# A change to a kernel

A Trainium2 kernel in Tile for eight cores. Each change is traced through the code before it is run; then its result is given, and at the end why.

## The inputs

From the reference program:

~~~python
kernel_name = 'mk_conv_attn_hybrid_d2_conv_nchw768_r2_1fb899'
~~~

The reference program's inputs, by name, type and shape, before any split over the cores:

~~~text
x: bfloat16 [8, 384, 32, 32]
L0_conv_conv_w: bfloat16 [384, 412]
L0_conv_conv_b: bfloat16 [384]
L1_attn_Wq: bfloat16 [384, 384]
L1_attn_Wk: bfloat16 [384, 384]
L1_attn_Wv: bfloat16 [384, 384]
L1_attn_Wo: bfloat16 [384, 384]
L1_attn_bo: bfloat16 [384]
L1_ffn_in_weight: bfloat16 [1536, 384]
L1_ffn_in_bias: bfloat16 [1536]
L1_ffn_out_weight: bfloat16 [1536, 384]
~~~

## The kernel

This version passes the check below. Lines that stand in the diff are not repeated here, as marked.

~~~python
from contextlib import ExitStack
from concourse import mybir
import concourse.bass as bass
from concourse.libnrt import (
    PhysicalAddress,
    get_dma_mask_from_physical,
    logical_to_physical_core_id,
)
BF = mybir.dt.bfloat16
F32 = mybir.dt.float32
ALU = mybir.AluOpType
AF = mybir.ActivationFunctionType
AX = mybir.AxisListType
ET = mybir.EngineType
N = 1024
C = 384
NH = 12
HID = 1536
SCALE = 32 ** (-0.5)
QW = 256
SENDS = [(0, 512), (512, 256), (768, 256)]
def input_shard_spec():
    return {"x": (("core_a", "core_b", "hbm"), None, None, None)}
def _ap(view, offset, dims):
    return bass.AP(view.tensor, view.offset + offset, [list(view.ap[0])] + dims)
def kernel(tc, ins, outs):
    nc = tc.nc
    out = outs[0]
    pid = nc.sync.partition_id()
    x = ins["x"].rearrange("o (j p) h w -> (o p) j (h w)", p=128)
    V, S, G, PE, SP = nc.vector, nc.scalar, nc.gpsimd, nc.tensor, nc.sync
    with (
        tc.sbuf_pool(name="const", bufs=1) as cp,
        tc.sbuf_pool(name="acts", bufs=1) as ap_,
        tc.sbuf_pool(name="work", bufs=2) as wp,
        tc.sbuf_pool(name="pT", bufs=8) as pp,
        tc.psum_pool(name="ring", bufs=3) as rp,
        tc.psum_pool(name="acc", bufs=1) as accp,
        ExitStack() as es,
    ):
        def ring(dt=F32, name="ring"):
            return rp.tile([128, 2, 512 if dt == F32 else 1024], dt, name=name, tag="ring")
        def bank(tag, dt=F32):
            return accp.tile([128, 512 if dt == F32 else 1024], dt, name=tag, tag=tag)
# ... lines 45 to 78 stand in the diff
        G.affine_select(out=gindT[:], in_=gindT[:], pattern=[[-1, C]], compare_op=ALU.is_ge,
                        fill=0.0, base=11, channel_multiplier=12)
        mean_w = cp.tile([128, 128], BF, name="mean_w")
        G.memset(mean_w[:], 1.0 / C)
        ones_w = cp.tile([128, 128], BF, name="ones_w")
        G.memset(ones_w[:], 1.0)
        mask = cp.tile([128, 32], BF, name="mask")
        maskf = cp.tile([128, 32], F32, name="maskf")
        G.memset(maskf[:], 0.0)
        for q in range(4):
            G.affine_select(out=maskf[:], in_=maskf[:], pattern=[[-1, 32]], compare_op=ALU.not_equal,
                            fill=1.0, base=-32 * q, channel_multiplier=1)
        G.tensor_copy(out=mask[:], in_=maskf[:])
        fpad = scr.tile([128, 3, 38, 38], BF, name="fpad")
        G.memset(fpad[:, :, 0:3, :], 0.0)
        G.memset(fpad[:, :, 35:38, :], 0.0)
        G.memset(fpad[:, :, 3:35, 0:3], 0.0)
        G.memset(fpad[:, :, 3:35, 35:38], 0.0)
# ... lines 97 to 134 stand in the diff
        V.scalar_tensor_tensor(out=ab[:, 1:2], in0=gs[:, 0:1], scalar=-1.0, in1=ab[:, 0:1], op0=ALU.mult, op1=ALU.mult)
        pg2 = bank("pvden")
        for j in range(3):
# ... lines 138 to 165 stand in the diff
                for j in range(3):
                    for q in range(4):
                        r = 4 * (b0 + b2) + q
                        PE.matmul(pgm[32 * q:32 * q + 32, b2, 0:266], lhsT=fpad[:, j, 3 + r, 3:35],
# ... lines 170 to 192 stand in the diff
        iv = invf[0:1, :]
        for fam, (off, step) in enumerate(((-99, 33), (-96, 32), (-93, 31), (-3, 1))):
            SP.dma_start(out=invs[7 * fam:7 * fam + 7, :],
                         in_=bass.AP(iv.tensor, iv.offset + 104 + off, [list(iv.ap[0]), [step, 7], [1, N]]))
        wo_nat = cp.tile([128, 3, C], BF, name="Wo_nat")
        SP.dma_start(out=wo_nat[:], in_=ins["L1_attn_Wo"].rearrange("(m p) c -> p m c", p=128))
        win_nat = cp.tile([128, 12, C], BF, name="win_nat")
# ... lines 200 to 252 stand in the diff
        def ln_rstd(dst, mu):
            S.activation(out=mu[:], in_=mu[:], func=AF.Ln)
            S.activation(out=dst, in_=mu[:], func=AF.Exp, scale=-0.5)
        def sq_act(o, i):
            S.activation(out=o, in_=i, func=AF.Square)
        def sq_dve(o, i):
            V.tensor_copy(out=o, in_=i)
            V.tensor_mul(out=o, in0=o, in1=o)
        rstd = ap_.tile([128, N], BF, name="rstd")
        qT = ap_.tile([128, 3, N], BF, name="qT")
        kT = ap_.tile([128, 3, N], BF, name="kT")
        vv = ap_.tile([128, 8, C], BF, name="vv")
        rT = wp.tile([128, 8], F32, name="rT")
        def proj_qk(dst, nm, m, hh, ps):
            hs = slice(hh * 512, (hh + 1) * 512)
# ... lines 268 to 305 stand in the diff
        def scores(c, g, kp):
            units = []
            for hp in range(2):
                units.append(ring(F32, "s"))
            for k2 in range(2):
                kb = 2 * kp + k2
                for h in range(4):
                    PE.matmul(units[h // 2][:, h % 2, k2 * QW:(k2 + 1) * QW],
                              lhsT=kT[32 * h:32 * h + 32, g, kb * 128:(kb + 1) * 128],
                              rhs=qT[32 * h:32 * h + 32, g, c * QW:(c + 1) * QW], start=True, stop=True,
                              tile_position=(32 * h, 0))
            return units
        def exps(units):
            pts = []
            for u in units:
                pt = pp.tile([128, 2, 2, QW], BF, name="pt", tag="pt")
                S.activation(out=pt[:].rearrange("p h k q -> p h (k q)"), in_=u[:], func=AF.Exp, scale=SCALE)
                pts.append(pt)
            return pts
        def pvden(acc, g, kp, pts):
            for k2 in range(2):
                kb = 2 * kp + k2
                for h in range(4):
                    PE.matmul(acc[32 * h:32 * h + 32, 0:QW], lhsT=vv[:, kb, (4 * g + h) * 32:(4 * g + h + 1) * 32],
                              rhs=pts[h // 2][:, h % 2, k2, :], start=(kb == 0), stop=False, tile_position=(0, 32 * h))
# ... lines 331 to 347 stand in the diff
                js = (0, 1) if half == 0 else (2,)
                for j in js:
                    for m in range(3):
                        PE.transpose(pt[:, (j % 2) * C + m * 128:(j % 2) * C + (m + 1) * 128],
                                     src[:, m, j * 128:(j + 1) * 128], ident[:])
                V.tensor_copy(out=dst[:, js[0]:js[0] + len(js), :],
                              in_=pt[:, 0:len(js) * C].rearrange("p (j c) -> p j c", j=len(js)))
                yield
        def fill_weights():
            yield from fill_transpose(WoT, wo_nat)
            for g4 in range(4):
                for m in range(3 * g4, 3 * g4 + 3):
                    junk = wp.tile([128, C], BF, name="junk", tag="junk")
                    rs = wp.tile([128, 1], F32, name="rs", tag="rs")
                    V.tensor_scalar(out=junk[:], in0=win_nat[:, m, :], scalar1=-1.0 / C, scalar2=None, op0=ALU.mult, op1=ALU.add, accum_out=rs[:])
                    G.tensor_scalar(out=win_nat[:, m, :], in0=win_nat[:, m, :], scalar1=rs[:], scalar2=1.0, op0=ALU.add, op1=ALU.mult)
                yield
            for g4 in range(4):
                yield from fill_transpose(winT[:, :, g4 * C:(g4 + 1) * C], win_nat[:, 3 * g4:3 * g4 + 3, :])
        def where(c):
            for i, (s0, w) in enumerate(SENDS):
                if s0 <= c * QW < s0 + w:
                    return i, slice(c * QW - s0, (c + 1) * QW - s0)
        def fill_pre(c):
            qs = slice(c * QW, (c + 1) * QW)
            ci, cs = where(c)
            po = None
            for m in range(3):
                if m != 1:
                    po = bank("fb")
                o = po[:, (m % 2) * QW:(m % 2 + 1) * QW]
                for j in range(3):
                    PE.matmul(o, lhsT=WoT[:, j, m * 128:(m + 1) * 128], rhs=o_sb[:, j, qs], start=(j == 0), stop=(j == 2))
                V.scalar_tensor_tensor(out=t2[:, m, qs], in0=o, scalar=biasT[:, 3 + m:4 + m], in1=t[:, m, qs],
                                       op0=ALU.add, op1=ALU.add)
                if m:
                    yield
# ... lines 385 to 391 stand in the diff
            ln_rstd(r2[:], mu)
            V.tensor_mul(out=n2[:, :, qs], in0=t2[:, :, qs], in1=_ap(r2[:], 0, [[0, 3], [1, QW]]))
            yield
            h_ = hid[ci]
            for k2 in range(6):
                ph = bank("fb")
                for i in range(2):
                    k = 2 * k2 + i
                    for j in range(3):
                        PE.matmul(ph[:, i * QW:(i + 1) * QW], lhsT=winT[:, j, k * 128:(k + 1) * 128], rhs=n2[:, j, qs],
                                  start=(j == 0), stop=(j == 2))
                for i in range(2):
                    k = 2 * k2 + i
                    V.tensor_scalar(out=h_[:, k, cs], in0=ph[:, i * QW:(i + 1) * QW], scalar1=biasT[:, 6 + k:7 + k],
                                    scalar2=None, op0=ALU.add)
                yield
        def fill_out(ci):
            s0, w = SENDS[ci]
            h_ = hid[ci]
            S.activation(out=h_[:], in_=h_[:], func=AF.Gelu)
            yield
            for m in range(3):
                py = bank("fb")
# ... lines 415 to 421 stand in the diff
            return logical_to_physical_core_id(arm.logical - arm.logical % 8 + r, arm.node_id_4, trn_type="TRN2")
        def send(cc, ci):
            s0, w = SENDS[ci]
            for arm in tc.SwitchCoreId([ET.Pool], n=128):
                r = arm.logical % 8
                dst = phys(arm, 0)
                if r:
                    pa = PhysicalAddress.from_phys(dst)
                    cc.remote_dma(recv[ci][:, r - 1], yt[ci][:], remote_sem=cc.sems[ci], pid=pa.pnc,
                                  routing_id=pa.rid, dma_engine_mask=get_dma_mask_from_physical(phys(arm, r), dst))
                else:
                    tot = sum(bin(get_dma_mask_from_physical(phys(arm, q), dst)).count("1") for q in range(1, 8))
                    cc.wait_entry_barrier(synchronizes=[recv[0][:]])
                    cc.wait_inc(cc.sems[ci], tot, acquire=[recv[ci][:]])
            with tc.If(pid == 0):
# ... lines 437 to 479 stand in the diff
~~~

## The check

Each version is built for the chip and then run in the instruction-level simulator with its race detector on. The run must end, and the outputs must be finite and agree with the reference within bounds. A version can fail by a data race, a semaphore race, a deadlock, NaN or inf, wrong values, a read of memory that it has not written, or a refusal by the build. The simulator fills memory that was never written with NaN and refuses most reads of bytes that still belong to an earlier tile. Tile gives a tile its slot at its first write; tiles of one tag take their slots in the order in which the code first writes them, while other ready work may be reordered; a deadlock over slots is found when the kernel is built.

## Change 1, to the kernel above

~~~diff
--- before.py
+++ after.py
@@ -45,34 +45,34 @@
         pro = ExitStack()
         scr = pro.enter_context(tc.sbuf_pool(name="scr", bufs=1))
         S.preload_act_table_set("natural_log_exp_and_others")
-        xs = ap_.tile([128, 3, N], BF, name="xs", tag="xo")
+        xs = scr.tile([128, 3, N], BF, name="xs")
         SP.dma_start(out=xs[:, 0], in_=x[:, 0])
         S.dma_start(out=xs[:, 1], in_=x[:, 1])
         SP.dma_start(out=xs[:, 2], in_=x[:, 2])
-        wc_nat = cp.tile([128, 3, C + 28], BF, name="wc_nat")
+        wc_nat = scr.tile([128, 3, C + 28], BF, name="wc_nat")
         SP.dma_start(out=wc_nat[:], in_=ins["L0_conv_conv_w"].rearrange("(m p) c -> p m c", p=128))
         w_nat = {}
         for nm in ("Wq", "Wk", "Wv"):
-            w_nat[nm] = cp.tile([128, 3, C], BF, name=f"{nm}_nat")
+            w_nat[nm] = scr.tile([128, 3, C], BF, name=f"{nm}_nat")
             SP.dma_start(out=w_nat[nm][:], in_=ins[f"L1_attn_{nm}"].rearrange("(m p) c -> p m c", p=128))
         bias_nat = cp.tile([18, 128], BF, name="bias_nat")
         SP.dma_start(out=bias_nat[0:3], in_=ins["L0_conv_conv_b"].rearrange("(m p) -> m p", p=128))
         SP.dma_start(out=bias_nat[3:6], in_=ins["L1_attn_bo"].rearrange("(m p) -> m p", p=128))
         SP.dma_start(out=bias_nat[6:18], in_=ins["L1_ffn_in_bias"].rearrange("(m p) -> m p", p=128))
-        idf = cp.tile([128, 128], F32, name="idf")
+        idf = scr.tile([128, 128], F32, name="idf")
         G.memset(idf[:], 0.0)
         G.affine_select(out=idf[:], in_=idf[:], pattern=[[-1, 128]], compare_op=ALU.not_equal,
                         fill=1.0, base=0, channel_multiplier=1)
         ident = cp.tile([128, 128], BF, name="ident")
         G.tensor_copy(out=ident[:], in_=idf[:])
-        gind = cp.tile([128, 3, 32], F32, name="gind")
+        gind = scr.tile([128, 3, 32], F32, name="gind")
         G.memset(gind[:], 1.0 / 12)
         for j in range(3):
             G.affine_select(out=gind[:, j], in_=gind[:, j], pattern=[[-12, 32]], compare_op=ALU.is_ge,
                             fill=0.0, base=128 * j, channel_multiplier=1)
             G.affine_select(out=gind[:, j], in_=gind[:, j], pattern=[[12, 32]], compare_op=ALU.is_ge,
                             fill=0.0, base=11 - 128 * j, channel_multiplier=-1)
-        gindT = cp.tile([32, C], F32, name="gindT")
+        gindT = scr.tile([32, C], F32, name="gindT")
         G.memset(gindT[:], 1.0)
         G.affine_select(out=gindT[:], in_=gindT[:], pattern=[[1, C]], compare_op=ALU.is_ge,
                         fill=0.0, base=0, channel_multiplier=-12)
@@ -97,38 +97,53 @@
         invf = scr.tile([28, 104 + N + 104], BF, name="invf")
         G.memset(invf[:, 0:104], 0.0)
         G.memset(invf[:, 104 + N:], 0.0)
-        def transpose_w(dst, src, cpy):
+        def transpose_w_pe(src):
             pt = ring(BF, "ptw")
             for m in range(3):
                 for j in range(3):
                     col = (j % 2) * C + m * 128
                     PE.transpose(pt[:, j // 2, col:col + 128], src[:, m, j * 128:(j + 1) * 128], ident[:])
+            return pt
+        def ptw_a(dst, pt, cpy):
             cpy(out=dst[:, 0:2, :], in_=pt[:, 0, 0:2 * C].rearrange("p (j c) -> p j c", j=2))
+        def ptw_b(dst, pt, cpy):
             cpy(out=dst[:, 2, :], in_=pt[:, 1, 0:C])
         def row_sums(w, m, rs):
             junk = wp.tile([128, C], BF, name="junk", tag="junk")
             S.activation(out=junk[:], in_=w[:, m, :], func=AF.Copy, scale=-1.0 / C, accum_out=rs[:, m:m + 1])
-        st = wp.tile([128, 2, 2, 6], F32, name="st")
+        ms = es.enter_context(tc.manual_schedule(engines={ET.PE, ET.Activation, ET.DVE}))
+        st = wp.tile([128, 3, 2, 6], F32, name="st")
         mv = wp.tile([128, 3, 2], F32, name="mv")
-        for j in range(2):
+        for j in (0, 2):
             for hh in range(2):
                 V.bn_stats(out=st[:, j, hh, :], in_=xs[:, j, hh * 512:(hh + 1) * 512])
             V.bn_aggr(out=mv[:, j, :], in_=st[:, j].rearrange("p a b -> p (a b)"))
         junkx = scr.tile([128, N], BF, name="junkx")
-        S.activation(out=junkx[:], in_=xs[:, 2], func=AF.Square, scale=1.0 / 32, accum_out=mv[:, 2, 1:2])
-        S.activation(out=junkx[:], in_=xs[:, 2], func=AF.Copy, scale=1.0 / 1024, accum_out=mv[:, 2, 0:1])
+        junky = scr.tile([128, N], BF, name="junky")
+        S.activation(out=junkx[:], in_=xs[:, 1], func=AF.Square, scale=1.0 / 32, accum_out=mv[:, 1, 1:2])
+        S.activation(out=junky[:], in_=xs[:, 1], func=AF.Copy, scale=1.0 / 1024, accum_out=mv[:, 1, 0:1])
         sq = wp.tile([128, 2], F32, name="sq")
-        V.tensor_mul(out=sq[:], in0=mv[:, 0:2, 0], in1=mv[:, 0:2, 0])
-        V.tensor_add(out=mv[:, 0:2, 1], in0=mv[:, 0:2, 1], in1=sq[:])
-        wcT = cp.tile([128, 3, C], BF, name="wcT")
-        transpose_w(wcT, wc_nat, S.copy)
+        m02 = mv[:, 0:3:2, :]
+        V.tensor_mul(out=sq[:], in0=m02[:, :, 0], in1=m02[:, :, 0])
+        V.tensor_add(out=m02[:, :, 1], in0=m02[:, :, 1], in1=sq[:])
+        wcT = scr.tile([128, 3, C], BF, name="wcT")
+        ptw = transpose_w_pe(wc_nat)
         pg = bank("fb")
-        for j in range(3):
-            PE.matmul(pg[0:32, 0:2], lhsT=gind[:, j, :], rhs=mv[:, j, :], start=(j == 0), stop=(j == 2))
+        for j in (1, 0, 2):
+            PE.matmul(pg[0:32, 0:2], lhsT=gind[:, j, :], rhs=mv[:, j, :], start=(j == 1), stop=(j == 2))
+        rsum = {}
+        for nm in ("Wq", "Wk", "Wv"):
+            rsum[nm] = cp.tile([128, 3], F32, name=f"rs{nm}")
+        def center_w(nm):
+            for m in range(3):
+                row_sums(w_nat[nm], m, rsum[nm])
+                G.tensor_scalar(out=w_nat[nm][:, m, :], in0=w_nat[nm][:, m, :], scalar1=rsum[nm][:, m:m + 1], scalar2=1.0,
+                                op0=ALU.add, op1=ALU.mult)
         gs = wp.tile([32, 4], F32, name="gs")
         V.tensor_copy(out=gs[:, 0:2], in_=pg[0:32, 0:2])
         V.tensor_mul(out=gs[:, 2:3], in0=gs[:, 0:1], in1=gs[:, 0:1])
         V.scalar_tensor_tensor(out=gs[:, 2:3], in0=gs[:, 1:2], scalar=1e-5, in1=gs[:, 2:3], op0=ALU.add, op1=ALU.subtract)
+        ptw_a(wcT, ptw, S.copy)
         S.activation(out=gs[:, 3:4], in_=gs[:, 2:3], func=AF.Ln)
         ab = wp.tile([32, 2], F32, name="ab")
         S.activation(out=ab[:, 0:1], in_=gs[:, 3:4], func=AF.Exp, scale=-0.5)
@@ -138,28 +153,29 @@
             PE.matmul(pg2[:, 2 * j:2 * j + 2], lhsT=gindT[:, j * 128:(j + 1) * 128], rhs=ab[:], start=True, stop=True)
         abc = wp.tile([128, 3, 2], F32, name="abc")
         V.tensor_copy(out=abc[:], in_=pg2[:, 0:6].rearrange("p (j t) -> p j t", t=2))
+        ptw_b(wcT, ptw, S.copy)
+        biasT = cp.tile([128, 18], F32, name="biasT")
+        pb = bank("fb", BF)
+        PE.transpose(pb[:, 0:18], bias_nat[:], ident[0:18, 0:18])
+        wccT = scr.tile([28, C], BF, name="wccT")
+        pb2 = bank("pvden", BF)
+        for m in range(3):
+            PE.transpose(pb2[0:28, m * 128:(m + 1) * 128], wc_nat[:, m, C:C + 28], ident[:])
+        S.copy(out=biasT[:], in_=pb[:, 0:18])
         f2 = scr.tile([128, 3, N], BF, name="f2")
         fin = fpad[:, :, 3:35, 3:35]
         for j in range(3):
             V.tensor_scalar(out=fin[:, j], in0=xs[:, j].rearrange("p (r c) -> p r c", c=32), scalar1=abc[:, j, 0:1],
                             scalar2=abc[:, j, 1:2], op0=ALU.mult, op1=ALU.add)
         for j in range(3):
-            G.tensor_mul(out=f2[:, j].rearrange("p (r c) -> p r c", c=32), in0=fin[:, j], in1=fin[:, j])
-        rsum = {}
-        for nm in ("Wq", "Wk", "Wv"):
-            rsum[nm] = cp.tile([128, 3], F32, name=f"rs{nm}")
-            for m in range(3):
-                row_sums(w_nat[nm], m, rsum[nm])
-            for m in range(3):
-                G.tensor_scalar(out=w_nat[nm][:, m, :], in0=w_nat[nm][:, m, :], scalar1=rsum[nm][:, m:m + 1], scalar2=1.0,
-                                op0=ALU.add, op1=ALU.mult)
+            S.activation(out=f2[:, j], in_=xs[:, j], func=AF.Square, scale=abc[:, j, 0:1], bias=abc[:, j, 1:2])
         gsb = scr.tile([128, 8, 266], BF, name="gsb")
         dg = scr.tile([128, 8, 28, 32], BF, name="dg")
         t16 = scr.tile([128, 8, 28, 16], BF, name="t16")
         t8 = scr.tile([128, 8, 28, 8], BF, name="t8")
         t4 = scr.tile([128, 8, 28, 4], BF, name="t4")
         mk = mask[:]
-        for bb in range(4):
+        def gram(bb):
             pgm = ring(F32, "pgm")
             b0 = 2 * bb
             for b2 in range(2):
@@ -170,23 +186,30 @@
                                   rhs=fpad[:, j, r:r + 7, :].rearrange("p a b -> p (a b)"),
                                   start=(j == 0), stop=(j == 2), tile_position=(0, 32 * q))
             S.copy(out=gsb[:, b0:b0 + 2, :], in_=pgm[:, :, 0:266])
+        def diag(E, bb):
+            b0 = 2 * bb
+            gv = gsb[:, b0:b0 + 2]
+            for fam, (off, step) in enumerate(((0, 39), (3, 38), (6, 37), (3 * 38, 1))):
+                E.tensor_mul(out=dg[:, b0:b0 + 2, fam * 7:(fam + 1) * 7, :],
+                             in0=_ap(gv, off, [[266, 2], [step, 7], [1, 32]]),
+                             in1=_ap(mk, 0, [[0, 2], [0, 7], [1, 32]]))
+            E.tensor_add(out=t16[:, b0:b0 + 2], in0=dg[:, b0:b0 + 2, :, 0:16], in1=dg[:, b0:b0 + 2, :, 16:32])
+            E.tensor_add(out=t8[:, b0:b0 + 2], in0=t16[:, b0:b0 + 2, :, 0:8], in1=t16[:, b0:b0 + 2, :, 8:16])
+            E.tensor_add(out=t4[:, b0:b0 + 2], in0=t8[:, b0:b0 + 2, :, 0:4], in1=t8[:, b0:b0 + 2, :, 4:8])
+        gram(0)
+        gram(1)
         pn = ring(F32, "pn")
         for hh in range(2):
             for j in range(3):
                 PE.matmul(pn[0:28, hh, :], lhsT=ones_w[:, 0:28], rhs=f2[:, j, hh * 512:(hh + 1) * 512], start=(j == 0), stop=(j == 2))
+        gram(2)
+        gram(3)
         lnt = scr.tile([28, N], F32, name="lnt")
-        for bb in range(4):
-            b0 = 2 * bb
-            gv = gsb[:, b0:b0 + 2]
-            for fam, (off, step) in enumerate(((0, 39), (3, 38), (6, 37), (3 * 38, 1))):
-                V.tensor_mul(out=dg[:, b0:b0 + 2, fam * 7:(fam + 1) * 7, :],
-                             in0=_ap(gv, off, [[266, 2], [step, 7], [1, 32]]),
-                             in1=_ap(mk, 0, [[0, 2], [0, 7], [1, 32]]))
-            V.tensor_add(out=t16[:, b0:b0 + 2], in0=dg[:, b0:b0 + 2, :, 0:16], in1=dg[:, b0:b0 + 2, :, 16:32])
-            V.tensor_add(out=t8[:, b0:b0 + 2], in0=t16[:, b0:b0 + 2, :, 0:8], in1=t16[:, b0:b0 + 2, :, 8:16])
-            V.tensor_add(out=t4[:, b0:b0 + 2], in0=t8[:, b0:b0 + 2, :, 0:4], in1=t8[:, b0:b0 + 2, :, 4:8])
-            if bb == 0:
-                V.tensor_scalar_max(out=lnt[:], in0=pn[0:28].rearrange("p a b -> p (a b)"), scalar1=1e-24)
+        diag(V, 0)
+        V.tensor_scalar_max(out=lnt[:], in0=pn[0:28].rearrange("p a b -> p (a b)"), scalar1=1e-24)
+        diag(G, 3)
+        diag(V, 1)
+        S.copy(out=wccT[:], in_=pb2[0:28, 0:C])
         S.activation(out=lnt[:], in_=lnt[:], func=AF.Ln)
         S.activation(out=invf[:, 104:104 + N], in_=lnt[:], func=AF.Exp, scale=-0.5)
         invs = scr.tile([28, N], BF, name="invs")
@@ -200,53 +223,55 @@
         SP.dma_start(out=win_nat[:], in_=ins["L1_ffn_in_weight"].rearrange("(m p) c -> p m c", p=128))
         wout = cp.tile([128, 12, C], BF, name="wout")
         SP.dma_start(out=wout[:], in_=ins["L1_ffn_out_weight"].rearrange("(m p) c -> p m c", p=128))
-        G.tensor_mul(out=invs[:], in0=invs[:], in1=invf[:, 104:104 + N])
-        biasT = cp.tile([128, 18], F32, name="biasT")
-        pb = bank("fb", BF)
-        PE.transpose(pb[:, 0:18], bias_nat[:], ident[0:18, 0:18])
-        S.copy(out=biasT[:], in_=pb[:, 0:18])
-        wccT = cp.tile([28, C], BF, name="wccT")
-        pb2 = bank("pvden", BF)
-        for m in range(3):
-            PE.transpose(pb2[0:28, m * 128:(m + 1) * 128], wc_nat[:, m, C:C + 28], ident[:])
-        S.copy(out=wccT[:], in_=pb2[0:28, 0:C])
-        wT = {}
-        for nm in ("Wq", "Wk", "Wv"):
-            wT[nm] = cp.tile([128, 3, C], BF, name=f"{nm}T")
-            transpose_w(wT[nm], w_nat[nm], S.copy)
         t = ap_.tile([128, 3, N], BF, name="t")
         pcv = [ring(F32, "pcv") for m in range(3)]
-        for hh in range(2):
-            for m in range(3):
+        wT = {}
+        for m in range(3):
+            nm = ("Wq", "Wk", "Wv")[m]
+            for hh in range(2):
                 for j in range(3):
                     PE.matmul(pcv[m][:, hh, :], lhsT=wcT[:, j, m * 128:(m + 1) * 128],
                               rhs=fpad[:, j, 3 + 16 * hh:19 + 16 * hh, 3:35], start=(j == 0), stop=False)
+                if m == 2:
+                    PE.matmul(pcv[m][:, hh, :], lhsT=ident[:], rhs=xs[:, m, hh * 512:(hh + 1) * 512], start=False, stop=False)
+            wT[nm] = cp.tile([128, 3, C], BF, name=f"{nm}T")
+            center_w(nm)
+            for tag, js in (("pvden", (0, 1)), ("fb", (2,))):
+                ptq = bank(tag, BF)
+                for j in js:
+                    for m2 in range(3):
+                        col = (j % 2) * C + m2 * 128
+                        PE.transpose(ptq[:, col:col + 128], w_nat[nm][:, m2, j * 128:(j + 1) * 128], ident[:])
+                S.copy(out=wT[nm][:, js[0]:js[0] + len(js), :], in_=ptq[:, 0:len(js) * C].rearrange("p (j c) -> p j c", j=len(js)))
+        diag(V, 2)
+        V.tensor_mul(out=invs[:], in0=invs[:], in1=invf[:, 104:104 + N])
         corrT = scr.tile([28, N], BF, name="corrT")
+        tsq = scr.tile([128, 3, N], BF, name="tsq")
         for hh in range(2):
             pc = bank(("pvden", "fb")[hh])
+            hs = slice(hh * 512, (hh + 1) * 512)
             for b in range(4 * hh, 4 * hh + 4):
                 for q in range(4):
                     PE.matmul(pc[0:28, (b % 4) * 128:(b % 4 + 1) * 128], lhsT=t4[:, b, :, q], rhs=ident[:],
                               start=(q == 0), stop=(q == 3))
-            hs = slice(hh * 512, (hh + 1) * 512)
             V.tensor_mul(out=corrT[:, hs], in0=pc[0:28, :], in1=invs[:, hs])
-        tsq = wp.tile([128, 3, N], BF, name="tsq", bufs=1)
-        for hh in range(2):
-            hs = slice(hh * 512, (hh + 1) * 512)
-            for m in range(3):
+            for m in (2, 0, 1):
                 PE.matmul(pcv[m][:, hh, :], lhsT=wccT[:, m * 128:(m + 1) * 128], rhs=corrT[:, hs], start=False, stop=True)
-            for m in range(3):
+            S.activation(out=t[:, 2, hs], in_=pcv[2][:, hh, :], func=AF.Identity, bias=biasT[:, 2:3])
+            for m in (0, 1):
                 V.scalar_tensor_tensor(out=t[:, m, hs], in0=pcv[m][:, hh, :], scalar=biasT[:, m:m + 1],
                                        in1=xs[:, m, hs], op0=ALU.add, op1=ALU.add)
+            V.tensor_mul(out=tsq[:, 2, hs], in0=t[:, 2, hs], in1=t[:, 2, hs])
+            for m in (0, 1):
                 S.activation(out=tsq[:, m, hs], in_=t[:, m, hs], func=AF.Square)
-        def ln_stats(pm, p2, src, srcsq, w):
+        def ln_stats(pm, p2, src, srcsq):
             for j in range(3):
                 PE.matmul(pm, lhsT=mean_w[:], rhs=src(j), start=(j == 0), stop=(j == 2))
             for j in range(3):
                 PE.matmul(p2, lhsT=mean_w[:], rhs=srcsq(j), start=(j == 0), stop=(j == 2))
-        def ln_var(pm, p2, w, mu_copy):
+        def ln_var(pm, p2, w, mu_sq):
             mu = wp.tile([128, w], F32, name="ln_mu", tag=f"ln_mu{w}")
-            mu_copy(mu[:], pm)
+            mu_sq(mu[:], pm)
             V.scalar_tensor_tensor(out=mu[:], in0=p2, scalar=1e-5, in1=mu[:], op0=ALU.add, op1=ALU.subtract)
             V.tensor_scalar_max(out=mu[:], in0=mu[:], scalar1=1e-5)
             return mu
@@ -268,38 +293,24 @@
             for j in range(3):
                 PE.matmul(ps, lhsT=wT[nm][:, j, m * 128:(m + 1) * 128], rhs=t[:, j, hs], start=(j == 0), stop=(j == 2))
             V.tensor_mul(out=dst[:, m, hs], in0=ps, in1=rstd[:, hs])
-        def proj_v(b, ps, act):
+        def proj_v(b, ps):
             for j in range(3):
                 PE.matmul(ps[:, 0:C], lhsT=t[:, j, b * 128:(b + 1) * 128], rhs=wT["Wv"][:, j, :], start=(j == 0), stop=(j == 2))
-            if act:
-                S.activation(out=vv[:, b, :], in_=ps[:, 0:C], func=AF.Copy, scale=rT[:, b:b + 1])
-            else:
-                V.tensor_scalar(out=vv[:, b, :], in0=ps[:, 0:C], scalar1=rT[:, b:b + 1], scalar2=None, op0=ALU.mult)
-        pr = bank("pvden")
-        for hh in range(2):
-            hs = slice(hh * 512, (hh + 1) * 512)
-            pms = ring(F32, "pms")
-            ln_stats(pms[:, 0, :], pms[:, 1, :], lambda j: t[:, j, hs], lambda j: tsq[:, j, hs], 512)
-            mu = ln_var(pms[:, 0, :], pms[:, 1, :], 512, sq_act)
-            ln_rstd(rstd[:, hs], mu)
-            ps = ring(F32, "pqk")
-            proj_qk(kT, "Wk", 0, hh, ps[:, 0, :])
-            proj_qk(qT, "Wq", 0, hh, ps[:, 1, :])
+            V.tensor_scalar(out=vv[:, b, :], in0=ps[:, 0:C], scalar1=rT[:, b:b + 1], scalar2=None, op0=ALU.mult)
+        def rstd_cols(hh, pr):
             for b in range(4 * hh, 4 * hh + 4):
                 PE.matmul(pr[:, b:b + 1], lhsT=rstd[0:1, b * 128:(b + 1) * 128], rhs=ones_w[0:1, 0:1], start=True, stop=True)
             V.tensor_copy(out=rT[:, 4 * hh:4 * hh + 4], in_=pr[:, 4 * hh:4 * hh + 4])
-            for b2 in range(2):
-                psv = ring(F32, "psv")
-                for i in range(2):
-                    proj_v(4 * hh + 2 * b2 + i, psv[:, i, :], True)
-        pro.close()
-        late = es.enter_context(tc.sbuf_pool(name="late", bufs=1))
-        o_sb = ap_.tile([128, 3, N], BF, name="o_sb", tag="xo")
-        recv = [late.tile([128, 7, 3, w], BF, name=f"recv{i}") for i, (_, w) in enumerate(SENDS)]
-        yt = [late.tile([128, 3, w], BF, name=f"y{i}") for i, (_, w) in enumerate(SENDS)]
-        orr = out.rearrange("b (j p) h w -> p b j (h w)", p=128)
+        h0, h1 = slice(0, 512), slice(512, 1024)
+        pms = ring(F32, "pms")
+        ln_stats(pms[:, 0, :], pms[:, 1, :], lambda j: t[:, j, h0], lambda j: tsq[:, j, h0])
+        mu0 = ln_var(pms[:, 0, :], pms[:, 1, :], 512, sq_act)
+        ln_rstd(rstd[:, h0], mu0)
+        ps = ring(F32, "pqk")
+        proj_qk(kT, "Wk", 0, 0, ps[:, 0, :])
+        proj_qk(qT, "Wq", 0, 0, ps[:, 1, :])
+        o_sb = ap_.tile([128, 3, N], BF, name="o_sb")
         t2 = ap_.tile([128, 3, N], BF, name="t2")
-        hid = [late.tile([128, 12, w], BF, name=f"hid{i}") for i, (_, w) in enumerate(SENDS)]
         n2 = ap_.tile([128, 3, N], BF, name="n2")
         winT = cp.tile([128, 3, HID], BF, name="winT")
         WoT = cp.tile([128, 3, C], BF, name="WoT")
@@ -331,17 +342,22 @@
                 for h in range(4):
                     PE.matmul(acc[32 * h:32 * h + 32, QW:2 * QW], lhsT=ones_w[:, 0:32],
                               rhs=pts[h // 2][:, h % 2, k2, :], start=False, stop=(kb == 7), tile_position=(0, 32 * h))
-        def normalise(acc, c, g):
-            rec = wp.tile([128, QW], F32, name="rec", tag="rec")
-            V.reciprocal(out=rec[:], in_=acc[:, QW:2 * QW])
-            V.tensor_mul(out=o_sb[:, g, c * QW:(c + 1) * QW], in0=acc[:, 0:QW], in1=rec[:])
+        def normalise(acc, c, g, last):
+            if last:
+                rec = wp.tile([128, QW], F32, name="rec", tag="rec")
+                S.activation(out=rec[:], in_=acc[:, QW:2 * QW], func=AF.Ln)
+                S.activation(out=rec[:], in_=rec[:], func=AF.Exp, scale=-1.0)
+                V.tensor_mul(out=o_sb[:, g, c * QW:(c + 1) * QW], in0=acc[:, 0:QW], in1=rec[:])
+                return
+            pd = wp.tile([128, 2 * QW], F32, name="pd", tag="pd")
+            V.tensor_copy(out=pd[:], in_=acc[:])
+            V.reciprocal(out=pd[:, QW:2 * QW], in_=pd[:, QW:2 * QW])
+            G.tensor_mul(out=o_sb[:, g, c * QW:(c + 1) * QW], in0=pd[:, 0:QW], in1=pd[:, QW:2 * QW])
         def fill_proj():
-            for g in (1, 2):
-                for hh in range(2):
-                    proj_qk(kT, "Wk", g, hh, bank("fb"))
-                    yield
-                    proj_qk(qT, "Wq", g, hh, bank("fb"))
-                    yield
+            for dst, nm, g, hh in ((kT, "Wk", 1, 0), (qT, "Wq", 1, 0), (kT, "Wk", 1, 1), (kT, "Wk", 2, 0), (qT, "Wq", 2, 0),
+                                   (kT, "Wk", 2, 1), (qT, "Wq", 0, 1), (qT, "Wq", 1, 1), (qT, "Wq", 2, 1)):
+                proj_qk(dst, nm, g, hh, bank("fb"))
+                yield
         def fill_transpose(dst, src):
             for half in range(2):
                 pt = bank("fb", BF)
@@ -385,7 +401,7 @@
             tq = wp.tile([128, 3, QW], BF, name="tq", tag="tq")
             V.tensor_mul(out=tq[:], in0=t2[:, :, qs], in1=t2[:, :, qs])
             pms = bank("fb")
-            ln_stats(pms[:, 0:QW], pms[:, QW:2 * QW], lambda j: t2[:, j, qs], lambda j: tq[:, j, :], QW)
+            ln_stats(pms[:, 0:QW], pms[:, QW:2 * QW], lambda j: t2[:, j, qs], lambda j: tq[:, j, :])
             mu = ln_var(pms[:, 0:QW], pms[:, QW:2 * QW], QW, sq_dve)
             yield
             r2 = wp.tile([128, QW], BF, name="r2", tag="r2")
@@ -415,7 +431,7 @@
                 for k in range(12):
                     PE.matmul(py[:, 0:w], lhsT=wout[:, k, m * 128:(m + 1) * 128], rhs=h_[:, k, :], start=(k == 0), stop=(k == 11))
                     if k % 3 == 2 and k < 11:
-                        yield
+                        yield True
                 V.tensor_add(out=yt[ci][:, m, :], in0=py[:, 0:w], in1=t2[:, m, s0:s0 + w])
                 yield
         def phys(arm, r):
@@ -437,43 +453,120 @@
                 SP.dma_start(out=orr[:, 0, :, s0:s0 + w], in_=yt[ci][:])
                 for j in range(3):
                     SP.dma_start(out=orr[:, 1:8, j, s0:s0 + w], in_=recv[ci][:, :, j])
+        def pre_tail(c):
+            qs = slice(c * QW, (c + 1) * QW)
+            ci, cs = where(c)
+            po = ring(F32, "po")
+            po2 = ring(F32, "po2")
+            tq = wp.tile([128, 3, QW], BF, name="tq", tag="tq")
+            for m in range(3):
+                o = (po[:, 0], po[:, 1], po2[:, 0])[m][:, 0:QW]
+                for j in range(3):
+                    PE.matmul(o, lhsT=WoT[:, j, m * 128:(m + 1) * 128], rhs=o_sb[:, j, qs], start=(j == 0), stop=(j == 2))
+                V.scalar_tensor_tensor(out=t2[:, m, qs], in0=o, scalar=biasT[:, 3 + m:4 + m], in1=t[:, m, qs],
+                                       op0=ALU.add, op1=ALU.add)
+                S.activation(out=tq[:, m, :], in_=t2[:, m, qs], func=AF.Square)
+            pms = ring(F32, "pmt")
+            ln_stats(pms[:, 0, 0:QW], pms[:, 1, 0:QW], lambda j: t2[:, j, qs], lambda j: tq[:, j, :])
+            mu = ln_var(pms[:, 0, 0:QW], pms[:, 1, 0:QW], QW, sq_act)
+            r2 = wp.tile([128, QW], BF, name="r2", tag="r2")
+            ln_rstd(r2[:], mu)
+            for j in range(3):
+                V.tensor_mul(out=n2[:, j, qs], in0=t2[:, j, qs], in1=r2[:])
+            S.activation(out=hid[1][:], in_=hid[1][:], func=AF.Gelu)
+            h_ = hid[ci]
+            for k2 in range(6):
+                ph = ring(F32, "ph") if k2 % 2 == 0 else ph
+                for i in range(2):
+                    k = 2 * k2 + i
+                    o = ph[:, k2 % 2, i * QW:(i + 1) * QW]
+                    for j in range(3):
+                        PE.matmul(o, lhsT=winT[:, j, k * 128:(k + 1) * 128], rhs=n2[:, j, qs], start=(j == 0), stop=(j == 2))
+                    S.activation(out=h_[:, k, cs], in_=o, func=AF.Gelu, bias=biasT[:, 6 + k:7 + k])
+        def out_tail(ci, banks):
+            s0, w = SENDS[ci]
+            for m in range(3):
+                py = banks(m)
+                for k in range(12):
+                    PE.matmul(py[:, 0:w], lhsT=wout[:, k, m * 128:(m + 1) * 128], rhs=hid[ci][:, k, :], start=(k == 0), stop=(k == 11))
+                V.tensor_add(out=yt[ci][:, m, :], in0=py[:, 0:w], in1=t2[:, m, s0:s0 + w])
         steps = [(c, g, kp) for c in range(4) for g in range(3) for kp in range(4)]
-        fillers = [fill_proj(), fill_weights()]
-        def run_filler(n):
-            while n > 0 and fillers:
-                try:
-                    next(fillers[0])
-                    n -= 1
-                except StopIteration:
-                    fillers.pop(0)
+        units = scores(*steps[0])
+        pts = exps(units)
+        pm_, p2_ = bank("pvden"), bank("fb")
+        ln_stats(pm_[:], p2_[:], lambda j: t[:, j, h1], lambda j: tsq[:, j, h1])
+        mu1 = ln_var(pm_[:], p2_[:], 512, sq_act)
+        ln_rstd(rstd[:, h1], mu1)
+        units = scores(*steps[1])
+        proj_qk(kT, "Wk", 0, 1, bank("fb"))
+        pr = bank("pvden")
+        rstd_cols(0, pr)
+        rstd_cols(1, pr)
+        for b in range(8):
+            proj_v(b, bank(("fb", "pvden")[b % 2]))
+        pro.close()
+        late = es.enter_context(tc.sbuf_pool(name="late", bufs=1))
+        recv = [late.tile([128, 7, 3, w], BF, name=f"recv{i}") for i, (_, w) in enumerate(SENDS)]
+        yt = [late.tile([128, 3, w], BF, name=f"y{i}") for i, (_, w) in enumerate(SENDS)]
+        orr = out.rearrange("b (j p) h w -> p b j (h w)", p=128)
+        hid = [late.tile([128, 12, w], BF, name=f"hid{i}") for i, (_, w) in enumerate(SENDS)]
+        fillers = [(0, fill_proj()), (0, fill_weights())]
+        holder = []
         with tc.collective(replica_groups=[list(range(8))], shared_outs=[r[:] for r in recv], sems=len(SENDS)) as cc:
-            with tc.manual_schedule(engines={ET.PE, ET.Activation, ET.DVE}):
-                units = scores(*steps[0])
-                prev = None
-                acc = None
-                done = []
-                for i in range(len(steps) + 1):
-                    if i < len(steps):
-                        pts = exps(units)
-                    if i + 1 < len(steps):
-                        units = scores(*steps[i + 1])
-                    if prev is not None:
-                        c, g, kp = steps[i - 1]
-                        if kp == 0:
-                            acc = bank("pvden")
-                        pvden(acc, g, kp, prev)
-                        if kp == 3:
-                            normalise(acc, c, g)
-                            if g == 2:
-                                done.append(c)
-                                if c < 3:
-                                    fillers.append(fill_pre(c))
-                                if c == 1:
-                                    fillers.append(fill_out(0))
-                    prev = pts
-                    run_filler(2 if i < 12 else 1)
-                run_filler(1000)
-                fillers += [fill_pre(3), fill_out(1), fill_out(2)]
-                run_filler(1000)
-            for ci in range(len(SENDS)):
-                send(cc, ci)
+            def run_filler(i, n):
+                while n > 0:
+                    ready = [f for f in fillers if f[0] <= i]
+                    if holder and holder[0] in ready:
+                        ready.remove(holder[0])
+                        ready.insert(0, holder[0])
+                    if not ready:
+                        return
+                    f = ready[0]
+                    try:
+                        held = next(f[1])
+                        n -= 1
+                        holder[:] = [f] if held else []
+                        if len(ready) > 1 and not held:
+                            fillers.remove(f)
+                            fillers.append(f)
+                    except StopIteration:
+                        holder.clear()
+                        fillers.remove(f)
+                        if f[2:] == ("out0",):
+                            send(cc, 0)
+            prev = pts
+            acc = None
+            for i in range(1, len(steps) + 1):
+                c, g, kp = steps[i - 1]
+                if i < len(steps):
+                    pts = exps(units)
+                if i + 1 < len(steps):
+                    units = scores(*steps[i + 1])
+                n = 2 if i < 12 else (1 if i < 24 else 1.5)
+                k = int(n * (i + 1)) - int(n * i)
+                if k == 2:
+                    run_filler(i, 1)
+                if kp == 0:
+                    acc = bank("pvden")
+                pvden(acc, g, kp, prev)
+                if kp == 3:
+                    normalise(acc, c, g, i == len(steps))
+                    if g == 2 and c < 3:
+                        fillers.append((i + 3, fill_pre(c)))
+                        if c == 1:
+                            fillers.append((i + 12, fill_out(0), "out0"))
+                prev = pts
+                run_filler(i, 1)
+            run_filler(1000, 1000)
+            pre_tail(3)
+            pb_ = {}
+            def banks1(m):
+                if m == 0:
+                    pb_[0] = bank("pvden")
+                if m == 2:
+                    pb_[2] = bank("fb")
+                return (pb_[0][:, 0:QW], pb_[0][:, QW:], pb_[2] if m == 2 else None)[m]
+            out_tail(1, banks1)
+            send(cc, 1)
+            out_tail(2, lambda m: ring(F32, "py")[:, 0, :])
+            send(cc, 2)
~~~

### Trace

1. Hunks in order.
- Input tiles (`xs`, `wc_nat`, `w_nat`, `idf`, `gind`, `gindT`) move to `scr`; `xs` loses tag `xo`.
- Statistics: `st` grows and channel block 1 goes to ScalarE. `manual_schedule` now opens here, through `es`. The weight transpose is split into `ptw_a` and `ptw_b`.
- `biasT` and `wccT` transposes come earlier, in banks `fb` and `pvden`. `f2` moves to ScalarE. `gram` and `diag` become functions, with `diag(G, 3)` on GpSimd.
- The convolution is ordered by m, with q/k/v transposes between; block 2's residual goes through an identity matmul; `tsq` moves to `scr`.
- Projections of half 1 move behind the first scores. `normalise` gains a GpSimd path with `pd`.
- `fill_proj` is reordered, the fillers rotate with a `holder`, `send(cc, 0)` moves inside the loop, and `pre_tail` and `out_tail` are new.

2. Space, padded to 32 bytes.
- const: 40576. acts: 2048 + 7 × 6144 = 45056. work: 9344 × 2 = 18688, including `pd` at 2048. pT: 8 × 2048 = 16384. Sum 120704.
- scr: 87904, from `xs` 6144, `fpad` 8672, `dg` 14336, `t16` 7168, `tsq` 6144 and the rest.
- Peak 208608. The late pool needs only 73728. The Trainium skill gives about 208 KiB usable, so about 4,200 bytes remain. The old peak, const + late, was about 211328 and passed. Space closes.
- PSUM: three ring slots of two banks plus `fb` and `pvden` make 8 banks.

3. Statistics. Are all of `mv` written? V writes j = 0 and 2; the two activations with `accum_out=mv[:, 1, ...]` write j = 1. `m02 = mv[:, 0:3:2, :]` adds the squared mean to blocks 0 and 2 only, which is right because block 1 already holds E[x²]. The pg group runs j = 1, 0, 2 with `start=(j == 1)`, so the first issued clears the bits and the last stops.

4. pcv[0] needs `V.tensor_scalar_max`, which reads pn and follows `diag(V, 0)`, which needs only gsb of gram 0. No later PE work feeds either, so fixed engine order closes no cycle.

5. `fb` and `pvden` in the prologue: pg is read by the `gs` copy before pb; pg2 is read by the `abc` copy before pb2. `S.copy(out=wccT[:]...)` precedes the S copies of every `ptq`, so the first `ptq` gets its bank. Each `ptq` holds at most 768 of 1024 bf16 columns. Does a transpose clear a pcv group's bits? Those are other banks, and first_mm clears only its own bank.

6. Convolution. pcv[m][:, hh] is one bank per half; only j = 0 starts. For m = 2, `lhsT=ident[:]` with `rhs=xs[:, m, ...]` adds the residual, and Identity with `biasT[:, 2:3]` completes it; for 0 and 1, V adds `xs`. The groups stay open until the corrT matmul with stop. diag covers 0, 3, 1, 2, all before the t4 reads. `f2` as Square(scale·x + bias) equals the old square up to bf16 rounding. GpSimd's diag touches SBUF only, with partition plus three dimensions.

7. First attention steps. steps[0] and steps[1] use kb 0 to 3, half 0 of kT and qT, both projected before. Slots: pms A, pqk B, s C and A, then B and C after `exps`. kT half 1 is projected before `scores(*steps[2])` at i = 1. `rstd_cols` for both halves precedes all eight `proj_v`, which precede the first `pvden`. `tsq` half 1 is read before `pro.close()`.

8. Does filler rotation outrun its readers? Two units run per trip for i < 12, alternating proj and weights.
- i = 1, 2: four units, proj units 1 and 2 (kT1h0, qT1h0). i = 3 issues scores(steps[4]), which needs exactly those. Exactly in time.
- steps[6], issued at i = 5, needs kT1h1, unit 3; four are done. steps[8] at i = 7 needs units 4 and 5; six are done. steps[10] at i = 9 needs unit 6; eight are done. qT half 1 finishes at i = 9, far before c = 2.
- Weights: 14 units. Totals are 18 at i = 9, 22 at i = 11, 23 at i = 12: 9 + 14 = 23. `fill_pre(0)` is ready only at i = 15, so WoT and winT are written first.

9. Later fillers. fill_pre has 10 units: pre(0) runs i = 15 to 24, pre(1) from 27 to 33, and `fill_out(0)` starts at 36 with hid[0] complete. Can another filler take `fb` while `py` is half accumulated? `yield True` sets `holder`, which is put first in `ready`. fill_pre yields only after m = 1 and m = 2, when po is fully read. That closes.

10. `send(cc, 0)`. Units from i = 36: fill_out's 13 mix with three of pre(2), so the StopIteration comes as unit 17, at i = 47. On core 0 Pool then waits for the others. Does anything need Pool afterwards? The last GpSimd multiply belongs to i = 44; i = 48 takes the `last` path on ScalarE and V. The other cores need only the entry signal from core 0, so no cycle appears. Whether an If inside `manual_schedule` is accepted is not shown by printed lines; its contents are Pool and SP work, outside the three listed engines.

11. normalise: `pd` copies all 512 columns, both halves written by pvden; Pool never reads PSUM. Two slots make the third copy wait for the first multiply, which is free to run.

12. Tail. `run_filler(1000, 1000)` finishes pre(2), so hid[1] is full before its Gelu. `pre_tail(3)` writes hid[2] by Gelu with bias straight from PSUM. po, po2 and pmt take three slots, ph reuses them after their readers. `banks1`: m = 0 and 1 share `pvden` columns 0:256 and 256:512; the second start clears bits of a finished group only, harmless to data, and Tile orders the bank's accesses. hid[1] and hid[2] are each activated once; all three sends occur.

13. Weighing. No printed line leads to a fault. The riskiest read is scores(steps[4]) at i = 3, closed by the `fill_proj` order with two units per trip; WoT is closed by the `i + 3` gate. The residue of doubt is the send and pool changes inside `manual_schedule`, and a headroom of about 4,200 bytes. The forecast is that the version passes.

Verdict before the run: it passes the check (chance of passing: 79 in 100).

### Result

The version passed the check.

## Why change 1 passed

A near version deadlocked:

~~~text
concourse.bass_interp.DeadlockException: Deadlock detected!
Tile fb_2322 (needed by I-2323, InstMatmult from kernel.py::396) is waiting for a slot of tag 'fb' (without tag= or offset=, a tile's tag is its name) of pool 'acc' (bufs=1); all of that tag's slots are held by fb_2304.
If the tiles on a line above must be live at the same time, raise bufs= for their tag or give some of them another tag.
Core 0, ins I-2324, InstMatmult from kernel.py::396 deadlocked waiting for instruction I-2323, InstMatmult from kernel.py::396 to start in instruction I-2324
[cut]
~~~

From that version to this one:

~~~diff
--- before.py
+++ after.py
@@ -432,5 +432,5 @@
                     PE.matmul(py[:, 0:w], lhsT=wout[:, k, m * 128:(m + 1) * 128], rhs=h_[:, k, :], start=(k == 0), stop=(k == 11))
                     if k % 3 == 2 and k < 11:
-                        yield
+                        yield True
                 V.tensor_add(out=yt[ci][:, m, :], in0=py[:, 0:w], in1=t2[:, m, s0:s0 + w])
                 yield
@@ -512,19 +512,24 @@
         hid = [late.tile([128, 12, w], BF, name=f"hid{i}") for i, (_, w) in enumerate(SENDS)]
         fillers = [(0, fill_proj()), (0, fill_weights())]
-        sent = []
+        holder = []
         with tc.collective(replica_groups=[list(range(8))], shared_outs=[r[:] for r in recv], sems=len(SENDS)) as cc:
             def run_filler(i, n):
                 while n > 0:
                     ready = [f for f in fillers if f[0] <= i]
+                    if holder and holder[0] in ready:
+                        ready.remove(holder[0])
+                        ready.insert(0, holder[0])
                     if not ready:
                         return
                     f = ready[0]
                     try:
-                        next(f[1])
+                        held = next(f[1])
                         n -= 1
-                        if len(ready) > 1:
+                        holder[:] = [f] if held else []
+                        if len(ready) > 1 and not held:
                             fillers.remove(f)
                             fillers.append(f)
                     except StopIteration:
+                        holder.clear()
                         fillers.remove(f)
                         if f[2:] == ("out0",):
~~~

The easiest place to break is tag `fb`, which has one slot in `acc` (`bufs=1`). `fill_out` keeps `py` open across three yields per m, at k = 2, 5 and 8, and the rotation could put `fill_pre` between those pieces.

PE is under `manual_schedule`, so its order is the written order. A `bank("fb")` matmul placed there waits for `py`'s slot, while the matmuls that finish `py` stand behind it on PE.

The near version rotated after every yield at which another filler was ready. Its message shows that shape: fb_2322, needed by a matmul of `kernel.py::396`, waits while fb_2304 holds the slot. By line count, 396 is the `WoT` matmul of `fill_pre`. Followed by hand, fb_2304 is the half-accumulated `py` of m = 1: that version writes its first three matmuls at i = 40, and at i = 41 `fill_pre(2)` asks for the `po` of m = 2.

Here `yield True` sets `holder`, `ready.insert(0, holder[0])` resumes that filler first, and `not held` stops its rotation. By hand: `fill_out(0)` starts at i = 36, is held at 37 and 38, and releases at 39 after `V.tensor_add` is written. Only then does `fill_pre(2)`, ready from 39, take its first unit. The pattern repeats at 40 to 42 and 43 to 45. The rule comes from the message and the code.

The trace in hindsight. Step 9 decided it, asking about a half-accumulated `py` and closing it with `holder`.

Step 9, "fill_pre yields only after m = 1 and m = 2", is false: it has 10 yields, two there, one after `ln_var`, one after `n2` and six in the `k2` loop. The bank's reader is written before each, so the closure stands.

Step 10, "On core 0 Pool then waits for the others", is false for `cc.wait_inc`: it holds no engine; later accesses to `recv[ci]` wait.

Step 2's "about 211328" recounts to 211264; 208608 and about 4,200 bytes left are confirmed.

The pass settles step 10's doubt about `send` inside `manual_schedule` and step 2's headroom, for build and simulator. A chip: not run.

To carry over. When generators that share a single-slot PSUM tag are interleaved under a fixed engine order, list each yield, ask whether a tile is still unfinished there, and check that the chooser must resume that same generator.
